# A change to a kernel

A Trainium2 kernel in raw Bass. Each change is traced through the code before it is run; then its result is given, and at the end why.

## The inputs

From the reference program:

~~~python
kernel_name = 'mk_vit_tower_cls_d1_tok_img768_r4_8ad60f'
~~~

The reference program's inputs, by name, type and shape:

~~~text
x: float32 [64, 3, 224, 224]
cls_tok: float32 [1, 1, 192]
L0_tok_W: float32 [192, 768]
L0_tok_b: float32 [192]
L0_attn_W_in: float32 [192, 768]
L0_attn_conv_w: float32 [4, 384, 384]
L0_attn_conv_b: float32 [384]
L0_attn_W_x: float32 [384, 32]
L0_attn_W_dt: float32 [384, 384]
L0_attn_b_dt: float32 [384]
L0_attn_A_log: float32 [384, 16]
L0_attn_D: float32 [384]
L0_attn_W_out: float32 [384, 192]
L0_attn_gamma: float32 [192]
L0_attn_beta: float32 [192]
L0_ffn_switch_w: float32 [192, 8]
L0_ffn_switch_b: float32 [8]
L0_ffn_w1: float32 [8, 192, 768]
L0_ffn_b1: float32 [8, 768]
L0_ffn_w2: float32 [8, 768, 192]
L0_ffn_b2: float32 [8, 192]
~~~

## The kernel

This version passes the check below. Parts that the changes do not touch are left out, as marked.

~~~python
from contextlib import ExitStack
import concourse.bass as bass
from concourse import mybir
F32 = mybir.dt.float32
I32 = mybir.dt.int32
BF16 = mybir.dt.bfloat16
U32 = mybir.dt.uint32
ALU = mybir.AluOpType
ACT = mybir.ActivationFunctionType
AX = mybir.AxisListType
ds = bass.ds
P = 128
IMAGES = 64
PAIRS = IMAGES // 2
PATCHES = 196
L = PATCHES + 1
TOK = IMAGES * L
N2 = 2 * L
H0 = 99
HSTEP = L - H0
DIM = 192
DLO = DIM - P
PD = 768
KP = PD // P
INNER = 384
MB = INNER // P
NS = 16
# ... lines 28 to 33 left out
COLS = 2 * IMAGES
# ... lines 35 to 44 left out
FOLDED = range(6)
SUMS = NS - len(FOLDED)
C_ON_POOL = (0, 2, 4, 6, 8, 10)
C_ON_DVE = tuple(s for s in range(NS) if s not in C_ON_POOL)
PIECES = (0, 2, 3)
POOL_SET = 8 + 2 * GRING
def need(eng, sem, count):
    if not isinstance(count, int) or count > 0:
        eng.wait_ge(sem, count)
def sums_until(s):
    return s + 1 - sum(1 for k in FOLDED if 2 * k <= s)
def build(nc, x, cls_tok, tok_w, tok_b, w_inx, w_zlo, w_zhi, conv_w, conv_b, w_x, w_dt, b_dt, a_log, d_skip, w_out, gamma,
# ... lines 57 to 60 left out
    with ExitStack() as ctx:
        def sb(name, shape, dt=F32):
            return ctx.enter_context(nc.sbuf_tensor(name, shape, dt))
        def sem(name):
            return ctx.enter_context(nc.semaphore(name))
        ident = sb("ident", [P, P])
        wtok = sb("wtok", [P, KP, DIM])
        v_lo = sb("v_lo", [P, TAPS, INNER])
        v_hi = sb("v_hi", [P, 2, INNER])
        wz_lo = sb("wz_lo", [P, INNER])
        wz_hi = sb("wz_hi", [DLO, INNER])
        wx = sb("wx", [P, MB, 4, 2 * NS])
        pick = sb("pick", [P, 2 * NS, P], BF16)
        wdt = sb("wdt", [P, MB, INNER])
        wout = sb("wout", [P, MB, DIM])
# ... lines 76 to 81 stand in the diff
        bet = sb("bet", [H0, DIM])
        sww_lo = sb("sww_lo", [P, E])
        sww_hi = sb("sww_hi", [DLO, E])
# ... lines 85 to 91 stand in the diff
            for k in shape:
                n *= k
            v = arena[0:parts, at[0]:at[0] + n]
            at[0] += n + n % 2
            if len(shape) == 2:
                v = v.rearrange("p (a b) -> p a b", a=shape[0])
            elif len(shape) == 3:
                v = v.rearrange("p (a b c) -> p a b c", a=shape[0], b=shape[1])
            elif len(shape) == 4:
                v = v.rearrange("p (a b c d) -> p a b c d", a=shape[0], b=shape[1], c=shape[2])
            return v
        patches = carve(P, KP, 2, L)
# ... lines 104 to 108 left out
        xz = [carve(P, 2 * MB, N2) for _ in range(2)]
        spv = carve(P, MB, N2)
        spe = carve(P, MB, N2)
        spl = carve(P, MB, N2)
        spt = carve(P, MB, N2)
        delta = [carve(P, MB, N2) for _ in range(2)]
        du = [carve(P, MB, N2) for _ in range(2)]
        bcf = carve(P, N2)
        c_copy = [carve(P, N2) for _ in C_ON_POOL]
        bc3 = [carve(P, L).bitcast(BF16) for _ in range(2)]
        y = carve(P, MB, N2)
        decay = [carve(P, MB, 2, L) for _ in range(A_BUFS)]
        hb_at = at[0]
        hb = [carve(P, MB, N2) for _ in range(B_BUFS)]
        rows = [carve(H0, 4, 2 * DIM) for _ in range(2)]
        h2_lo = carve(P, 4, H0)
        h2_hi = carve(DLO, 4, H0)
# ... lines 126 to 129 left out
        raw_taps = arena[:, hb_at:hb_at + TAPS * MB * INNER].rearrange("p (t k n) -> p t k n", t=TAPS, k=MB)
        raw_win = y.rearrange("p a b -> p (a b)")[:, 0:MB * DIM].rearrange("p (k n) -> p k n", k=MB)
        a_end = at[0]
        at[0] = 0
# ... lines 134 to 151 left out
        before = carve(H0, H0)
# ... lines 153 to 171 left out
        wp = [carve(P, FF + KF * DIM + KF) for _ in range(2)]
        w1h = [carve(DLO, FF) for _ in range(2)]
        b2r = [carve(P, DIM) for _ in range(2)]
        g_lo = [carve(P, TS) for _ in range(2)]
        g_hi = [carve(DLO, TS) for _ in range(2)]
# ... lines 177 to 183 stand in the diff
        ps_k = pb[5:7]
        ps_t = pb[7]
        ps_g = pb[3:5]
        s_const = sem("consts_landed")
        s_taps = sem("raw_taps_landed")
# ... lines 189 to 196 left out
        s_tokmm = sem("tok_product_done")
        s_hres = sem("residual_copied")
        s_h = sem("h_ready")
# ... lines 200 to 207 left out
        s_gev = sem("front_product_copied")
        s_x = sem("x_ready")
        s_z = sem("z_ready")
        s_bcrest = sem("bc_rest_ready")
        s_bcmid = sem("bc_second_part_ready")
        s_bc3 = sem("bc_parts_ready")
        s_bb = sem("b_spread")
        s_cb = sem("c_spread")
        s_spa = sem("softplus_abs")
        s_spe = sem("softplus_exp")
# ... lines 218 to 224 stand in the diff
        s_bx = sem("bx_ready")
        s_scan = sem("scan_done")
        s_mul = sem("hc_ready")
        s_mulp = sem("hc_by_gpsimd_ready")
        s_cc = sem("c_copied")
# ... lines 230 to 232 left out
        s_ysum = sem("state_sum_done")
        s_yev = sem("y_ready")
        s_ysz = sem("y_gated")
        s_opmm = sem("out_product_done")
# ... lines 237 to 283 left out
        BC, DT, Z = MB, MB + 1, 2 * MB + 1
        def bank(t):
            return ps_k[t - Z] if Z <= t < Z + 2 else ps_t
        def o_tile(c):
            return ps_k[c // 2][0:H0, (c % 2) * DIM:(c % 2 + 1) * DIM]
# ... lines 289 to 300 left out
        def _(sp):
            for dst, src in (
                (wtok[:, :, :], tok_w), (wz_lo[:, :], w_zlo), (wz_hi[:, :], w_zhi), (wdt[:, :, :], w_dt),
                (wout[:, :, :], w_out), (cb[:, :], conv_b), (bdt[:, :], b_dt), (dsk[:, :], d_skip), (neg_a[:, :, :], a_log),
                (tok_bias[:, 0, :], tok_b.partition_broadcast(H0)), (tok_bias[:, 1, :], tok_b.partition_broadcast(H0)),
# ... lines 306 to 308 left out
            ):
                sp.dma_start(dst, src).then_inc(s_const, 16)
# ... lines 311 to 313 left out
            sp.dma_start(tok_bias[0:1, 0, :], cls_tok).then_inc(s_clsrow, 16)
            def load_patches(n):
                need(sp, s_tokmm, 2 * n)
                sp.dma_start(patches[:, :, :, 1:L], x[ds(n, 1)].rearrange("o p k b n -> (o p) k b n")
                             if not isinstance(n, int) else x[n]).then_inc(s_patch, 16)
            def store_rows(n, r):
                sp.wait_ge(s_rows, n + 1)
                t = rows_dram[ds(n * N2, N2), :].rearrange("(b t) d -> t b d", b=2)
# ... lines 322 to 334 left out
            with sp.Fori(4, PAIRS - 3, 2) as i:
                body(i, 0, True)
                body(i + 1, 1, True)
            body(PAIRS - 2, 0, False)
            body(PAIRS - 1, 1, False)
            store_rows(PAIRS - 1, 1)
# ... lines 341 to 365 left out
            for r in range(2):
                sp.wait_ge(s_stored[r], 16 * PAIRS)
# ... lines 368 to 370 left out
        def _(pool):
            pool.memset(ident[:, :], 0.0).then_inc(s_pool0, 1)
            pool.memset(minus_half[:, :], -0.5).then_inc(s_pool0, 1)
            pool.wait_ge(s_pool0, 2)
            pool.affine_select(out=ident[:, :], in_=ident[:, :], compare_op=ALU.not_equal, fill=1.0, base=0,
                               pattern=[[-1, P]], channel_multiplier=1).then_inc(s_pool0, 1)
            def rstd(n, which):
                s_in, mv, rs, nb, s_out = ((s_ve1, mv1, rs1, nb1, s_rs1), (s_ve2, mv2, rs2, nb2, s_rs2),
                                           (s_ve3, mv3, rs3, nb3, s_rs3))[which - 1]
                pool.wait_ge(s_in, n + 1)
                pool.tensor_tensor(rs[:, :], mv[:, :, 1], minus_half[0:H0, :], ALU.pow).then_inc(s_pow[which - 1], 1)
                pool.wait_ge(s_pow[which - 1], n + 1)
                pool.tensor_tensor(nb[:, :], mv[:, :, 0], rs[:, :], ALU.mult).then_inc(s_out, 1)
            def times_c(n, s):
                x = C_ON_POOL.index(s)
                pool.wait_ge(s_scan, NS * n + s + 1)
                pool.wait_ge(s_cc, len(C_ON_POOL) * n + x + 1)
# ... lines 388 to 393 stand in the diff
                a, b = hb[2 * k % B_BUFS], hb[(2 * k + 1) % B_BUFS]
                pool.tensor_tensor(b[:, :, :], a[:, :, :], b[:, :, :], ALU.add).then_inc(s_fold, 1)
            def apply_gamma(n, r):
                pool.wait_ge(s_onorm, n + 1)
                v = rows[r][:, :, 0:DIM]
                pool.tensor_tensor(v, v, gam[:, :].unsqueeze(1).to_broadcast([H0, 4, DIM]), ALU.mult).then_inc(s_gam, 1)
            def gate_y(n, r):
                pool.wait_ge(s_yev, MB * (n + 1))
                pool.wait_ge(s_z, n + 1)
                pool.tensor_tensor(y[:, :, :], y[:, :, :], xz[r][:, MB:2 * MB, :], ALU.mult).then_inc(s_ysz, 1)
            def add_beta(n):
                pool.wait_ge(s_hres, n + 1)
                pool.tensor_tensor(hres[:, :, :], hres[:, :, :], bet[:, :].unsqueeze(1).to_broadcast([H0, 4, DIM]),
                                   ALU.add).then_inc(s_hbeta, 1)
            def add_residual(n, r):
                pool.wait_ge(s_gam, n + 1)
# ... lines 410 to 417 stand in the diff
                pool.tensor_tensor(du[r][:, :, :], delta[r][:, :, :], xz[r][:, 0:MB, :], ALU.mult).then_inc(s_du, 1)
            def body(i, r, front, tokens):
                back = not isinstance(i, int) or i >= 1
                o = 1 - r
                for j in range(NS):
                    if back:
# ... lines 424 to 426 left out
                            add_beta(i - 1)
                        if j == 5:
                            rstd(i - 1, 2)
                        if j == 6:
                            apply_gamma(i - 1, o)
# ... lines 432 to 452 stand in the diff
                body(i, 0, True, True)
                body(i + 1, 1, True, True)
            body(PAIRS - 2, 0, True, False)
            body(PAIRS - 1, 1, False, False)
            n = PAIRS - 1
            gate_y(n, 1)
            add_beta(n)
            rstd(n, 2)
            apply_gamma(n, 1)
            add_residual(n, 1)
            rstd(n, 3)
            pool.wait_ge(s_stored[0], 16 * PAIRS)
            pool.wait_ge(s_stored[1], 16 * PAIRS)
            pool.wait_ge(s_lg, PAIRS)
# ... lines 467 to 531 left out
        def _(act):
# ... lines 533 to 535 left out
            act.activation(neg_a[:, :, :], neg_a[:, :, :], ACT.Copy, scale=-1.0).then_inc(s_nega, 1)
            def decays(n, r, s):
                b = s % A_BUFS
                if s == 0:
                    act.wait_ge(s_delta, n + 1)
                need(act, s_scan, NS * n + s - A_BUFS + 1)
                for m in range(MB):
# ... lines 543 to 548 stand in the diff
                act.activation(hres[:, :, :], h[r][:, :, :], ACT.Copy).then_inc(s_hres, 1)
            def normalise(n, dst, src, rs, nb, s_rs, s_out):
                act.wait_ge(s_rs, n + 1)
                for c in range(4):
                    ins = act.activation(dst(c), src(c), ACT.Identity, scale=rs[:, c:c + 1], bias=nb[:, c:c + 1])
                ins.then_inc(s_out, 1)
# ... lines 555 to 563 left out
            def copy_front_t(n, b):
# ... lines 565 to 567 left out
                act.activation(t_lo[:, b, 1:L + 1], ps_k[b][:, 0:L], ACT.Copy)
                act.activation(t_hi[0:DLO, b, 1:L + 1], ps_k[b][0:DLO, L:2 * L], ACT.Copy)
                act.activation(t_hi[DLO:P, b, 0:L], ps_k[b][0:DLO, L:2 * L], ACT.Copy).then_inc(s_trf_copied, 1)
            def copy_c(n, s):
                x = C_ON_POOL.index(s)
                act.wait_ge(s_cb, NS * n + s + 1)
                need(act, s_mulp, len(C_ON_POOL) * (n - 1) + x + 1)
                act.activation(c_copy[x], ps_c[:, 0:N2], ACT.Copy).then_inc(s_cc, 1)
            def copy_product(n, r, t):
                act.wait_ge(s_gmm, 10 * n + t + 1)
                src = bank(t)[:, 0:N2]
                if t < BC:
                    if t == 0:
                        need(act, s_yev, MB * (n - 1))
                        need(act, s_du, n - 1)
                    ins = act.activation(xz[r][:, t, :], src, ACT.Identity, bias=cb[:, t:t + 1])
                elif t == BC:
                    need(act, s_cb, NS * (n - 1))
                    need(act, s_bc3, n)
                    act.activation(bcf, src, ACT.Copy)
                    ins = act.activation(bc3[r], src, ACT.Copy)
                elif t < Z:
# ... lines 590 to 602 stand in the diff
            def silu_z(n, r):
                act.wait_ge(s_gev, 10 * (n + 1))
                act.activation(xz[r][:, MB:2 * MB, :], xz[r][:, MB:2 * MB, :], ACT.Silu).then_inc(s_z, 1)
            def softplus(n):
                act.wait_ge(s_gev, 10 * n + Z)
                act.activation(spe[:, :, :], spe[:, :, :], ACT.Exp, scale=-1.0).then_inc(s_spe, 1)
                act.wait_ge(s_spe, n + 1)
                act.activation(spl[:, :, :], spe[:, :, :], ACT.Ln, bias=1.0).then_inc(s_spl, 1)
            def copy_back_t(n, b):
# ... lines 612 to 614 left out
                act.activation(h2_lo[:, 2 * b:2 * b + 2, :], ps_t[:, 0:2 * H0], ACT.Copy)
                act.activation(h2_hi[:, 2 * b:2 * b + 2, :], ps_t[0:DLO, 2 * H0:4 * H0], ACT.Copy).then_inc(s_trb_copied, 1)
            def body(i, r, front, tokens):
                back = not isinstance(i, int) or i >= 1
                o = 1 - r
                n = i + 1
                for j in range(NS):
                    if j == 0:
                        copy_product(i, r, Z + 2)
                        if front:
                            copy_front_t(n, 0)
                            copy_front_t(n, 1)
                    if front:
                        for t in {2: (0,), 5: (1,), 7: (2,), 9: (BC,), 10: (DT,), 11: (DT + 1,), 12: (DT + 2,),
                                  14: (Z,), 15: (Z + 1,)}.get(j, ()):
# ... lines 630 to 641 stand in the diff
                        row_norm(i - 1, o)
                    if back and j == 13:
                        copy_back_t(i - 1, 0)
                    if back and j == 13:
                        copy_back_t(i - 1, 1)
                    if j in C_ON_POOL:
                        copy_c(i, j)
                    if j + LEAD < NS:
                        decays(i, r, j + LEAD)
                    elif front:
                        decays(n, o, j + LEAD - NS)
# ... lines 653 to 665 stand in the diff
                decays(0, 0, s)
            for i in range(4):
                body(i, i % 2, True, True)
            with act.Fori(4, PAIRS - 3, 2) as i:
                body(i, 0, True, True)
# ... lines 671 to 676 stand in the diff
            copy_back_t(PAIRS - 1, 1)
            act.wait_ge(s_exin, 1)
            act.activation(ex, ex, ACT.Exp).then_inc(s_exout, 1)
            def tile_copies(k, r):
                act.wait_ge(s_mtr, k + 1)
                need(act, s_m1, KF * (k - 1))
                act.activation(g_lo[r], ps_t[:, 0:TS], ACT.Copy)
                act.activation(g_hi[r], ps_t[0:DLO, TS:2 * TS], ACT.Copy).then_inc(s_mtc, 1)
            def gelus(k, r):
                b1 = wp[r][:, FF + KF * DIM:]
                need(act, s_m2, 2 * (k - 1))
                for f in range(KF):
                    act.wait_ge(s_m1, KF * k + f + 1)
                    act.activation(hid[r][:, f, :], (ps_y + ps_g[0:1])[f % 4][:, 0:TS], ACT.Gelu,
                                   bias=b1[:, f:f + 1]).then_inc(s_hid, 1)
# ... lines 692 to 702 left out
        def _(pe):
            pe.wait_ge(s_taps, 32)
            n = 0
            for k in range(TAPS):
                for lo, m in ((0, P), (P, DLO)):
# ... lines 708 to 714 left out
            def tok(n, b, first, last):
                if first == 0:
                    if b == 0:
                        pe.wait_ge(s_patch, 16 * (n + 1))
                    need(pe, s_trf_copied, 2 * n)
# ... lines 720 to 727 stand in the diff
                if b == 0:
                    pe.wait_ge(s_hn, n + 1)
                need(pe, s_gev, 10 * (n - 1) + Z + 1 + b)
                for f in (1, 0):
                    c = f * HSTEP
                    pe.transpose(ps_k[b][:, c:c + H0], hn[:, 2 * b + f, 0:P], ident[0:H0, 0:H0])
                    mm = pe.transpose(ps_k[b][0:DLO, L + c:L + c + H0], hn[:, 2 * b + f, P:DIM], ident[0:H0, 0:H0])
                mm.then_inc(s_trf, 1)
            def product(n, r, t, first=0, last=6):
                o = bank(t)
                if first == 0:
                    if t == 0:
                        pe.wait_ge(s_trf_copied, 2 * (n + 1))
                    if t == BC:
                        pe.wait_ge(s_x, n + 1)
                    if t in (Z, Z + 1):
                        need(pe, s_h, min(n + 2, PAIRS) if isinstance(n, int) else n + 2)
                    elif t == Z + 2:
                        need(pe, s_lg, n - 1)
                        pe.wait_ge(s_gev, 10 * n + Z)
                    else:
                        need(pe, s_gev, 10 * n + t)
                if t < BC:
                    c = slice(t * P, (t + 1) * P)
                    for k in range(first, last):
                        if k < TAPS:
                            mm = pe.matmul(o[:, 0:N2], v_lo[:, k, c], t_lo[:, :, k:k + L], start=(k == 0), stop=False)
                        else:
                            k2 = k - TAPS
                            mm = pe.matmul(o[:, 0:N2], v_hi[:, k2, c], t_hi[:, :, 2 * k2:2 * k2 + L], start=False,
                                           stop=(k2 == 1))
                elif t == BC:
                    for k in range(MB):
                        mm = pe.matmul(o[:, 0:N2], wx[:, k].rearrange("p c n -> p (c n)"), xz[r][:, k, :], start=(k == 0),
                                       stop=(k == MB - 1))
                elif t < Z:
                    for k in range(MB):
                        mm = pe.matmul(o[:, 0:N2], wdt[:, k, (t - DT) * P:(t - DT + 1) * P], xz[r][:, k, :],
                                       start=(k == 0), stop=(k == MB - 1))
                else:
                    c = slice((t - Z) * P, (t - Z + 1) * P)
                    pe.matmul(o[:, 0:N2], wz_lo[:, c], t_lo[:, :, 1:L + 1], start=True, stop=False)
                    mm = pe.matmul(o[:, 0:N2], wz_hi[:, c], t_hi[0:DLO, :, 1:L + 1], start=False, stop=True)
                if last == 6:
                    mm.then_inc(s_gmm, 1)
            def spread_b(n, r, s):
                if s == 0:
                    pe.wait_ge(s_bc3, n + 1)
                need(pe, s_bx, NS * n + s)
                pe.matmul(ps_b[:, 0:N2], pick[:, s, :], bc3[r], start=True, stop=True).then_inc(s_bb, 1)
            def spread_c(n, r, s):
                c_used(pe, n if s else n - 1, (s - 1) % NS)
                pe.matmul(ps_c[:, 0:N2], pick[:, NS + s, :], bc3[r], start=True, stop=True).then_inc(s_cb, 1)
            def state_sum(n, s):
                if sums_until(s) == 1:
                    need(pe, s_yev, MB * n)
                if s // 2 in FOLDED:
                    pe.wait_ge(s_fold, len(FOLDED) * n + s // 2 + 1)
                else:
                    c_applied(pe, n, s)
                for m in range(MB):
# ... lines 789 to 794 stand in the diff
                    if isinstance(n, int) and n >= PAIRS - 2:
                        pe.wait_ge(s_gev, 10 * PAIRS)
                        pe.wait_ge(s_onorm, n)
                    else:
                        pe.wait_ge(s_trf_copied, 2 * (n + 3))
                for f in range(2):
                    c = b * L + f * HSTEP
                    for k in range(MB):
                        mm = pe.matmul(ps_k[b][0:H0, f * DIM:(f + 1) * DIM], y[:, k, c:c + H0], wout[:, k, :],
                                       start=(k == 0), stop=(k == MB - 1))
                mm.then_inc(s_opmm, 1)
            def back_t(n, r, b):
                if b == 0:
                    pe.wait_ge(s_rows, n + 1)
                    pe.wait_ge(s_gev, min(10 * (n + 2) + Z, 10 * PAIRS) if isinstance(n, int) else 10 * (n + 2) + Z)
                need(pe, s_trb_copied, 2 * n + b)
                for f in range(2):
                    src = rows[r][:, 2 * b + f, DIM:2 * DIM]
                    pe.transpose(ps_t[:, f * H0:(f + 1) * H0], src[:, 0:P], ident[0:H0, 0:H0])
                    mm = pe.transpose(ps_t[0:DLO, (2 + f) * H0:(3 + f) * H0], src[:, P:DIM], ident[0:H0, 0:H0])
# ... lines 815 to 822 left out
            def body(i, r, front, tokens):
                back = not isinstance(i, int) or i >= 1
                o = 1 - r
                n = i + 1
                for j in range(NS):
                    if back and j == 2:
                        out_product(i - 1, 0)
                    if back and j == 3:
                        out_product(i - 1, 1)
                    if back and j == 14:
                        router(i - 1)
                    if front:
                        for args in {0: ((0, 0, 3),), 1: ((0, 3, 6),), 2: ((1, 0, 1),), 3: ((1, 1, 2),), 4: ((1, 2, 6),),
                                     5: ((2, 0, 3),), 6: ((2, 3, 6),), 8: ((BC,),), 9: ((DT,),), 10: ((DT + 1,),),
                                     11: ((DT + 2,),), 13: ((Z,),), 14: ((Z + 1,),), 15: ((Z + 2,),)}.get(j, ()):
                            product(n, o, *args)
                    if tokens:
# ... lines 840 to 842 left out
                    if back and j == 12:
                        back_t(i - 1, o, 0)
                    if back and j == 13:
                        back_t(i - 1, o, 1)
                    if tokens and j == 15:
                        front_t(i + 2, 0)
                        front_t(i + 2, 1)
                    if j + 2 < NS:
                        spread_b(i, r, j + 2)
                    elif front:
                        spread_b(n, o, j + 2 - NS)
                    if j + 1 < NS:
                        spread_c(i, r, j + 1)
                    elif front:
                        spread_c(n, o, 0)
                    if j >= 2 and j % 2 == 0 and j // 2 - 1 in FOLDED:
# ... lines 859 to 864 stand in the diff
            pe.wait_ge(s_vcopy, VPROD + 2)
            tok(0, 0, 0, 2 * KP)
            tok(0, 1, 0, 2 * KP)
            front_t(0, 0)
            front_t(0, 1)
            tok(1, 0, 0, 2 * KP)
            tok(1, 1, 0, 2 * KP)
# ... lines 872 to 880 left out
            with pe.Fori(4, PAIRS - 3, 2) as i:
                body(i, 0, True, True)
                body(i + 1, 1, True, True)
            body(PAIRS - 2, 0, True, False)
            body(PAIRS - 1, 1, False, False)
            n = PAIRS - 1
# ... lines 887 to 891 left out
            def rank(src):
                for half in range(2):
                    v = src.rearrange("p e c -> p (e c)")[:, half * 512:(half + 1) * 512]
                    pe.matmul(ps_k[half][0:H0, :], before, v, start=True, stop=True)
                    mm = pe.matmul(ps_g[half][0:H0, :], every, v, start=True, stop=True)
                mm.then_inc(s_ranked, 1)
            pe.wait_ge(s_pool0, 3 + POOL_SET + 2)
            pe.wait_ge(s_lg, PAIRS)
            pe.wait_ge(s_ohr, 1)
            rank(oh)
            with pe.Fori(0, BISECT, 1) as t:
                pe.wait_ge(s_cnt, t + 1)
                pe.matmul(ps_y[0][0:H0, 0:E], every, cnt, start=True, stop=True).then_inc(s_bis, 1)
            pe.wait_ge(s_cnt, BISECT + 1)
            pe.matmul(ps_y[0][0:H0, 0:E], every, cnt, start=True, stop=True).then_inc(s_bis, 1)
            pe.wait_ge(s_tie, 1)
            rank(sel)
            def tile_t(k, g):
                pe.wait_ge(s_gat[g], 64 * ((k - g) // GRING + 1) if isinstance(k, int) else 64 // GRING * (k - g) + 64)
                need(pe, s_mtc, k)
                for f in range(2):
                    pe.transpose(ps_t[:, f * P:(f + 1) * P], grow[g][:, f, DIM:DIM + P], ident[:, :])
                    mm = pe.transpose(ps_t[0:DLO, TS + f * P:TS + (f + 1) * P], grow[g][:, f, DIM + P:2 * DIM], ident[:, :])
                mm.then_inc(s_mtr, 1)
            def hidden(k, r):
                pe.wait_ge(s_w[r], 48 * ((k - r) // 2 + 1) if isinstance(k, int) else 24 * (k - r) + 48)
                pe.wait_ge(s_mtc, k + 1)
                for f in range(KF):
                    o = (ps_y + ps_g[0:1])[f % 4][:, 0:TS]
                    need(pe, s_hid, KF * k + f - 3)
                    c = slice(f * P, (f + 1) * P)
                    pe.matmul(o, wp[r][:, c], g_lo[r], start=True, stop=False)
                    pe.matmul(o, w1h[r][:, c], g_hi[r], start=False, stop=True).then_inc(s_m1, 1)
            def expert_out(k, r):
                w2 = wp[r][:, FF:FF + KF * DIM].rearrange("p (f d) -> p f d", f=KF)
                need(pe, s_mbias, k)
                for f in range(2):
                    for c in range(KF):
                        if f == 0:
                            pe.wait_ge(s_hid, KF * k + c + 1)
                        mm = pe.matmul(ps_k[f][:, 0:DIM], hid[r][:, c, f * P:(f + 1) * P], w2[:, c, :], start=(c == 0),
# ... lines 933 to 947 left out
        def _(dve):
# ... lines 949 to 951 left out
            for b in range(A_BUFS):
                ins = dve.memset(decay[b][:, :, :, 0:1], 0.0)
            ins.then_inc(s_dve0, 1)
            n = 0
            for k in range(TAPS):
# ... lines 957 to 960 left out
                o = v_hi[0:DLO, k // 2, :] if k % 2 == 0 else v_hi[DLO:P, k // 2, :]
                dve.tensor_copy(o, ps_g[n % 2][0:DLO, 0:INNER]).then_inc(s_vcopy, 1)
                n += 1
            dve.wait_ge(s_const, 16 * CONSTS)
            dve.wait_ge(s_clsrow, 16)
            dve.memset(rows[0][:, :, :], 0.0).then_inc(s_vcopy, 1)
            dve.memset(rows[1][:, :, :], 0.0).then_inc(s_vcopy, 1)
            dve.memset(pick[:, :, :], 0.0).then_inc(s_pick, 1)
            dve.wait_ge(s_pool0, 3)
# ... lines 970 to 984 stand in the diff
                for c in range(4):
                    ins = dve.bn_stats(st[:, c, :], src(c))
                ins.then_inc(s_st, 1)
                dve.wait_ge(s_clsrow, 16)
                dve.wait_ge(s_st, n + 1)
                for c in range(4):
                    ins = dve.bn_aggr(mv[:, c, :], st[:, c, :])
                ins.then_inc(s_mv, 1)
                dve.wait_ge(s_mv, n + 1)
# ... lines 994 to 1000 stand in the diff
                    dve.wait_ge(s_du, n + 1)
                dve.wait_ge(s_bb, NS * n + s + 1)
                u, m = (s - B_BUFS, n) if s >= B_BUFS else (s - B_BUFS + NS, n - 1)
                if u % 2 == 0 and u // 2 in FOLDED:
                    need(dve, s_fold, len(FOLDED) * m + u // 2 + 1)
                else:
                    need(dve, s_ysum, SUMS * m + sums_until(u))
                dve.tensor_tensor(hb[s % B_BUFS][:, :, :], du[r][:, :, :],
                                  ps_b[:, 0:N2].unsqueeze(1).to_broadcast([P, MB, N2]), ALU.mult).then_inc(s_bx, 1)
            def scan(n, s):
                b, a = s % B_BUFS, s % A_BUFS
                dve.wait_ge(s_a, NS * n + s + 1)
                dve.wait_ge(s_bx, NS * n + s + 1)
                v = hb[b].rearrange("p m t -> p (m t)")
                dve.tensor_tensor_scan(v, decay[a].rearrange("p m b t -> p (m b t)"), v, 0.0, ALU.mult,
                                       ALU.add).then_inc(s_scan, 1)
            def times_c(n, s):
                dve.wait_ge(s_scan, NS * n + s + 1)
# ... lines 1019 to 1041 stand in the diff
            def row_stats(n, r):
                stats(n, lambda c: rows[r][:, c, 0:DIM], st3, mv3, s_h2, s_st3, s_mv3, s_ve3)
            def take_logits(n):
                dve.wait_ge(s_lgmm, n + 1)
                dve.tensor_tensor(logits[:, ds(4 * n, 4), :], ps_t[0:H0, 0:4 * E].rearrange("p (c e) -> p c e", c=4),
                                  swb[:, :].unsqueeze(1).to_broadcast([H0, 4, E]), ALU.add).then_inc(s_lg, 1)
            def softplus_t(n):
# ... lines 1049 to 1064 stand in the diff
                for j in range(NS):
                    scan(i, j)
                    if j + 1 < NS:
                        bx(i, r, j + 1)
                    elif front:
                        bx(i + 1, o, 0)
# ... lines 1071 to 1079 stand in the diff
                            row_stats(i - 1, o)
# ... lines 1081 to 1100 stand in the diff
            with dve.Fori(4, PAIRS - 3, 2) as i:
                body(i, 0, True, True)
                body(i + 1, 1, True, True)
# ... lines 1104 to 1111 stand in the diff
            steps = [0]
            def link(ins):
                steps[0] += 1
                ins.then_inc(s_d, 1)
                dve.wait_ge(s_d, steps[0])
            def by_column(v):
                return v.unsqueeze(1).to_broadcast([H0, E, COLS])
            def by_expert(v):
                return v.unsqueeze(2).to_broadcast([H0, E, COLS])
            def last(v):
                return v.unsqueeze(2).to_broadcast([H0, COLS, E])
            dve.wait_ge(s_stored[0], 16 * PAIRS)
            dve.wait_ge(s_stored[1], 16 * PAIRS)
            dve.wait_ge(s_pool0, 3 + POOL_SET + 2)
            dve.wait_ge(s_lg, PAIRS)
            link(dve.tensor_reduce(exv, logits[:, :, :], AX.X, ALU.max))
            dve.tensor_tensor(ex, logits[:, :, :], last(exv), ALU.subtract).then_inc(s_exin, 1)
            dve.wait_ge(s_exout, 1)
            link(dve.tensor_reduce(exv, ex, AX.X, ALU.max))
            link(dve.tensor_reduce(rsum, ex, AX.X, ALU.add))
            link(dve.reciprocal(rsum, rsum))
            link(dve.tensor_tensor(prob, exv, rsum, ALU.mult))
            sel_c = sel.rearrange("p e c -> p (e c)").rearrange("p (c e) -> p c e", e=E)
            link(dve.tensor_tensor(sel_c, ex, last(exv), ALU.is_ge))
            link(dve.tensor_tensor(sel_c, sel_c, weights8.unsqueeze(1).to_broadcast([H0, COLS, E]), ALU.mult))
            link(dve.tensor_reduce(vmax, sel_c, AX.X, ALU.max))
            link(dve.tensor_tensor(oh, sel_c.rearrange("p c e -> p e c"), by_column(vmax), ALU.is_equal))
            link(dve.tensor_tensor(oh, oh, by_column(valid), ALU.mult))
            dve.tensor_tensor(member, oh, by_column(prob), ALU.mult).then_inc(s_ohr, 1)
            def ranks(times):
                dve.wait_ge(s_ranked, times)
                for e in range(E):
                    c = (e % 4) * COLS
                    ins = dve.tensor_tensor_scan(tot[:, e, :], one_cols, ps_g[e // 4][0:H0, c:c + COLS], 0.0, ALU.mult,
                                                 ALU.add)
                link(ins)
                for half in range(2):
                    v = slice(half * 4, half * 4 + 4)
                    ins = dve.tensor_tensor(place[:, v, :], tot[:, v, :], ps_g[half][0:H0, :].rearrange(
                        "p (e c) -> p e c", e=4), ALU.subtract)
                link(ins)
                for half in range(2):
                    v = slice(half * 4, half * 4 + 4)
                    ins = dve.tensor_tensor(place[:, v, :], place[:, v, :], ps_k[half][0:H0, :].rearrange(
                        "p (e c) -> p e c", e=4), ALU.add)
                link(ins)
# ... lines 1158 to 1160 left out
            link(dve.tensor_scalar(n_e, n_e, float(TS - 1), None, ALU.add))
# ... lines 1162 to 1164 left out
            link(dve.tensor_tensor_scan(tile_end, one_cols[:, 0:E], tiles_e, 0.0, ALU.mult, ALU.add))
            link(dve.tensor_tensor(base_e, tile_end, tiles_e, ALU.subtract))
            link(dve.tensor_scalar(base_e, base_e, float(TS), None, ALU.mult))
            link(dve.tensor_tensor(place, place, by_expert(base_e), ALU.add))
            link(dve.tensor_tensor(place, place, oh, ALU.mult))
            link(dve.tensor_reduce(destf, place.rearrange("p e c -> p c e"), AX.X, ALU.add))
# ... lines 1171 to 1175 left out
            link(dve.scalar_tensor_tensor(out=destf, in0=destf, scalar=float(SC), in1=vmax, op0=ALU.mult, op1=ALU.add))
            link(dve.tensor_scalar(vmax, valid, -65536.0, 65536.0, ALU.mult, ALU.add))
            link(dve.tensor_tensor(destf, destf, vmax, ALU.add))
            link(dve.tensor_copy(desti, destf))
            link(dve.tensor_tensor(tile_cmp, tile_no.unsqueeze(2).to_broadcast([1, TILES, E]),
                                   tile_end[0:1, :].unsqueeze(1).to_broadcast([1, TILES, E]), ALU.is_ge))
            link(dve.tensor_reduce(tile_no, tile_cmp, AX.X, ALU.add))
# ... lines 1183 to 1196 left out
            def halve(t):
                c = [base + PER * t]
                def chain(ins):
                    c[0] = c[0] + 1
                    ins.then_inc(s_d, 1)
                    dve.wait_ge(s_d, c[0])
                chain(dve.tensor_tensor(mid_t, lo_t, hi_t, ALU.add))
                chain(dve.tensor_scalar(mid_t, mid_t, 0.5, None, ALU.mult))
                chain(dve.tensor_tensor(sel, member, by_expert(mid_t), ALU.is_ge))
                dve.tensor_reduce(cnt, sel, AX.X, ALU.add).then_inc(s_cnt, 1)
                dve.wait_ge(s_bis, t + 1)
                total = ps_y[0][0:H0, 0:E]
                dve.scalar_tensor_tensor(out=lo_c, in0=total, scalar=float(CAP), in1=mid_t, op0=ALU.is_ge, op1=ALU.mult)
                chain(dve.scalar_tensor_tensor(out=hi_c, in0=total, scalar=float(CAP), in1=mid_t, op0=ALU.is_ge,
                                               op1=ALU.add))
# ... lines 1212 to 1223 left out
            dve.tensor_reduce(cnt, sel, AX.X, ALU.add).then_inc(s_cnt, 1)
            dve.wait_ge(s_bis, BISECT + 1)
            link(dve.tensor_scalar(room, ps_y[0][0:H0, 0:E], -1.0, float(CAP), ALU.mult, ALU.add))
            link(dve.tensor_tensor(sel, member, by_expert(lo_t), ALU.is_equal))
            dve.tensor_tensor(sel, sel, oh, ALU.mult).then_inc(s_tie, 1)
            ranks(2)
            link(dve.tensor_tensor(place, place, by_expert(room), ALU.is_lt))
            link(dve.tensor_tensor(place, place, sel, ALU.mult))
            link(dve.tensor_tensor(sel, member, by_expert(lo_t), ALU.is_gt))
            link(dve.tensor_tensor(place, place, sel, ALU.add))
            link(dve.tensor_reduce(vmax, place.rearrange("p e c -> p c e"), AX.X, ALU.add))
            link(dve.tensor_tensor(gates[:, :, 0], prob, vmax, ALU.mult))
            link(dve.tensor_scalar(vmax, vmax, -1.0, 1.0, ALU.mult, ALU.add))
            dve.tensor_tensor(gates[:, :, 1], prob, vmax, ALU.mult).then_inc(s_gate, 1)
# ... lines 1238 to 1244 left out
            def kept_input(k, g, r):
                dve.wait_ge(s_gat[g], 64 * ((k - g) // GRING + 1) if isinstance(k, int) else 64 // GRING * (k - g) + 64)
                for f in range(2):
                    ins = dve.scalar_tensor_tensor(out=mt[r][:, f, :], in0=grow[g][:, f, DIM:2 * DIM],
                                                   scalar=ggate[g][:, f, 1:2], in1=grow[g][:, f, 0:DIM], op0=ALU.mult,
                                                   op1=ALU.add)
                ins.then_inc(s_keepx, 1)
            def finish(k, g, r):
# ... lines 1253 to 1255 left out
                for f in range(2):
                    dve.wait_ge(s_m2, 2 * k + f + 1)
                    ins = dve.tensor_tensor(mo[r][:, f, :], ps_k[f][:, 0:DIM], b2r[r], ALU.add)
                ins.then_inc(s_mbias, 1)
                dve.wait_ge(s_mbias, k + 1)
                dve.wait_ge(s_keepx, k + 1)
                for f in range(2):
                    ins = dve.scalar_tensor_tensor(out=mo[r][:, f, :], in0=mo[r][:, f, :], scalar=ggate[g][:, f, 0:1],
                                                   in1=mt[r][:, f, :], op0=ALU.mult, op1=ALU.add)
                ins.then_inc(s_mo[g], 1)
# ... lines 1266 to 1280 left out
def kernel(x, cls_tok, L0_tok_W, L0_tok_b, L0_attn_W_in, L0_attn_conv_w, L0_attn_conv_b, L0_attn_W_x, L0_attn_W_dt,
# ... lines 1282 to 1299 left out
    xt = a(x).reshape(PAIRS, 2, 3, side, 16, side, 16).transpose(0, 2, 4, 6, 1, 3, 5)
    xt = xt.reshape(PAIRS, KP, P, 2, PATCHES).transpose(0, 2, 1, 3, 4)
    arrays = {
        "x": xt,
        "cls_tok": a(cls_tok).reshape(1, DIM),
        "tok_w": blocks(a(L0_tok_W).T, KP),
# ... lines 1306 to 1332 left out
~~~

## The check

Each version is built for the chip and then run in the instruction-level simulator with its race detector on. The run must end, and the outputs must be finite and agree with the reference within bounds. A version can fail by a data race, a semaphore race, a deadlock, NaN or inf, wrong values, a read of memory that it has not written, or a refusal by the build. The simulator fills memory that was never written with NaN and refuses most reads of bytes that still belong to an earlier tile.

## Change 1, to the kernel above

~~~diff
--- before.py
+++ after.py
@@ -76,6 +76,7 @@
         cb = sb("cb", [P, MB])
         bdt = sb("bdt", [P, MB])
         dsk = sb("dsk", [P, MB])
+        skip_diag = sb("skip_diag", [P, MB, P])
         neg_a = sb("neg_a", [P, MB, NS])
         tok_bias = sb("tok_bias", [H0, 2, DIM])
         gam = sb("gam", [H0, DIM])
@@ -85,7 +86,7 @@
         swb = sb("swb", [H0, E])
         minus_half = sb("minus_half", [P, 4])
         logits = sb("logits", [H0, COLS, E])
-        arena = sb("arena", [P, 42500])
+        arena = sb("arena", [P, 38200])
         at = [0]
         def carve(parts, *shape):
             n = 1
@@ -177,7 +178,7 @@
         hid = [carve(P, KF, TS) for _ in range(2)]
         mo = [carve(P, 2, DIM) for _ in range(2)]
         mt = [carve(P, 2, DIM) for _ in range(2)]
-        assert max(a_end, at[0]) <= 42500, (a_end, at[0])
+        assert max(a_end, at[0]) <= 38200, (a_end, at[0])
         pb = [ctx.enter_context(nc.psum_tensor(f"bank{i}", [P, 512], F32)) for i in range(8)]
         ps_y = pb[0:3]
         ps_b, ps_c = pb[3:5]
@@ -218,7 +219,7 @@
         s_spt = sem("softplus_rounded")
         s_spc = sem("softplus_rest")
         s_spl = sem("softplus_ln")
-        s_spd = sem("softplus_sum")
+        s_spd = sem("softplus_e_added")
         s_delta = sem("delta_ready")
         s_du = sem("du_ready")
         s_a = sem("decay_ready")
@@ -388,6 +389,9 @@
                 v = hb[s % B_BUFS]
                 pool.tensor_tensor(v[:, :, :], v[:, :, :], c_copy[x].unsqueeze(1).to_broadcast([P, MB, N2]),
                                    ALU.mult).then_inc(s_mulp, 1)
+            def rest_bc(n, r):
+                pool.wait_ge(s_gev, 10 * n + BC + 1)
+                pool.tensor_tensor(bcf, bcf, bc3[r], ALU.subtract).then_inc(s_bcrest, 1)
             def fold(n, k):
                 c_applied(pool, n, 2 * k)
                 c_applied(pool, n, 2 * k + 1)
@@ -410,8 +414,11 @@
                 pool.wait_ge(s_hbeta, n + 1)
                 pool.tensor_tensor(rows[r][:, :, 0:DIM], rows[r][:, :, 0:DIM], hres[:, :, :], ALU.add).then_inc(s_h2, 1)
             def softplus_rest(n):
+                pool.wait_ge(s_spe, n + 1)
+                pool.tensor_tensor(spv[:, :, :], spv[:, :, :], spe[:, :, :], ALU.add).then_inc(s_spd, 1)
                 pool.wait_ge(s_spt, n + 1)
-                pool.tensor_tensor(spt[:, :, :], spe[:, :, :], spt[:, :, :], ALU.subtract).then_inc(s_spc, 1)
+                pool.wait_ge(s_spd, n + 1)
+                pool.tensor_tensor(spv[:, :, :], spv[:, :, :], spt[:, :, :], ALU.subtract).then_inc(s_spc, 1)
             def make_du(n, r):
                 pool.wait_ge(s_delta, n + 1)
                 need(pool, s_bx, NS * (n - 1))
@@ -432,21 +439,24 @@
                             add_residual(i - 1, o)
                         if j == 8:
                             rstd(i - 1, 3)
+                    if front and j == 9:
+                        rest_bc(i + 1, o)
                     if front and j == 13:
                         softplus_rest(i + 1)
                     if j in C_ON_POOL:
                         times_c(i, j)
+                    if front and j == 13:
+                        make_du(i + 1, o)
                     if tokens and j == 13:
                         rstd(i + 2, 1)
-                    if front and j == 13:
-                        make_du(i + 1, o)
                     if j % 2 and j // 2 in FOLDED:
                         fold(i, j // 2)
             pool.wait_ge(s_dve0, CLEAR)
             rstd(0, 1)
-            rstd(1, 1)
+            rest_bc(0, 0)
             softplus_rest(0)
             make_du(0, 0)
+            rstd(1, 1)
             for i in range(4):
                 body(i, i % 2, True, True)
             with pool.Fori(4, PAIRS - 3, 2) as i:
@@ -543,6 +553,18 @@
                     d = delta[r][:, m, :].rearrange("p (b t) -> p b t", b=2)[:, :, 1:L]
                     ins = act.activation(decay[b][:, m, :, 1:L], d, ACT.Exp, scale=neg_a[:, m, s:s + 1])
                 ins.then_inc(s_a, 1)
+            def take_y(n):
+                act.wait_ge(s_ysum, SUMS * (n + 1))
+                need(act, s_opmm, 2 * n)
+                for m in range(MB):
+                    act.activation(y[:, m, :], ps_y[m][:, 0:N2], ACT.Copy).then_inc(s_yev, 1)
+            def embed(n, r, b):
+                need(act, s_hres, n - 1)
+                act.wait_ge(s_tokmm, 2 * n + b + 1)
+                ins = act.activation(h[r][:, 2 * b:2 * b + 2, :], ps_k[b][0:H0, 0:2 * DIM].rearrange(
+                    "p (f d) -> p f d", f=2), ACT.Copy)
+                if b:
+                    ins.then_inc(s_h, 1)
             def copy_residual(n, r):
                 need(act, s_h2, n)
                 act.wait_ge(s_h, n + 1)
@@ -590,13 +612,16 @@
                     m = t - DT
                     if m == 0:
                         need(act, s_delta, n)
-                    act.activation(spv[:, m, :], src, ACT.Identity, bias=bdt[:, m:m + 1])
+                    act.activation(spv[:, m, :], src, ACT.Relu, bias=bdt[:, m:m + 1])
                     ins = act.activation(spe[:, m, :], src, ACT.Abs, bias=bdt[:, m:m + 1])
                 else:
                     if t == Z:
                         need(act, s_ysz, n - 1)
                     ins = act.activation(xz[r][:, MB + t - Z, :], src, ACT.Copy)
                 ins.then_inc(s_gev, 1)
+            def middle_bc(n, r):
+                act.wait_ge(s_bcrest, n + 1)
+                act.activation(bc3[r][DLO:P], bcf[DLO:P], ACT.Copy).then_inc(s_bcmid, 1)
             def silu_x(n, r):
                 act.wait_ge(s_gev, 10 * n + BC)
                 act.activation(xz[r][:, 0:MB, :], xz[r][:, 0:MB, :], ACT.Silu).then_inc(s_x, 1)
@@ -630,12 +655,18 @@
                             copy_product(n, o, t)
                         if j == 7:
                             silu_x(n, o)
+                        if j == 11:
+                            middle_bc(n, o)
                         if j == 12:
                             softplus(n)
+                    if tokens and j in (11, 12):
+                        embed(i + 2, r, j - 11)
                     if j == 7:
                         silu_z(i, r)
                     if j == 9:
                         copy_residual(i, r)
+                    if back and j == 1:
+                        take_y(i - 1)
                     if back and j == 6:
                         out_norm(i - 1, o)
                     if back and j == 9:
@@ -653,13 +684,18 @@
                     if tokens and j == 14:
                         front_norm(i + 2, r)
             act.wait_ge(s_dve0, CLEAR)
+            embed(0, 0, 0)
+            embed(0, 0, 1)
             front_norm(0, 0)
             copy_front_t(0, 0)
             copy_front_t(0, 1)
+            embed(1, 1, 0)
+            embed(1, 1, 1)
             for t in range(Z + 2):
                 if t == BC:
                     silu_x(0, 0)
                 copy_product(0, 0, t)
+            middle_bc(0, 0)
             softplus(0)
             front_norm(1, 1)
             for s in range(LEAD):
@@ -671,6 +707,7 @@
                 body(i + 1, 1, True, True)
             body(PAIRS - 2, 0, True, False)
             body(PAIRS - 1, 1, False, False)
+            take_y(PAIRS - 1)
             out_norm(PAIRS - 1, 1)
             row_norm(PAIRS - 1, 1)
             copy_back_t(PAIRS - 1, 0)
@@ -720,8 +757,11 @@
                     need(pe, s_onorm, n - 2)
                 for a in range(first, last):
                     f, c = a // KP, a % KP
+                    if c == 0:
+                        pe.matmul(ps_k[b][0:H0, f * DIM:(f + 1) * DIM], ident[0:H0, 0:H0], tok_bias[:, f, :], start=True,
+                                  stop=False)
                     mm = pe.matmul(ps_k[b][0:H0, f * DIM:(f + 1) * DIM], patches[:, c, b, f * HSTEP:f * HSTEP + H0],
-                                   wtok[:, c, :], start=(c == 0), stop=(c == KP - 1))
+                                   wtok[:, c, :], start=False, stop=(c == KP - 1))
                 if last == 2 * KP:
                     mm.then_inc(s_tokmm, 1)
             def front_t(n, b):
@@ -789,6 +829,9 @@
                     mm = pe.matmul(ps_y[m][:, 0:N2], ident[:, :], hb[s % B_BUFS][:, m, :], start=(sums_until(s) == 1),
                                    stop=(s == NS - 1))
                 mm.then_inc(s_ysum, 1)
+            def skip_term(r):
+                for m in range(MB):
+                    pe.matmul(ps_y[m][:, 0:N2], skip_diag[:, m, :], xz[r][:, m, :], start=False, stop=False)
             def out_product(n, b):
                 if b == 0:
                     pe.wait_ge(s_ysz, n + 1)
@@ -859,6 +902,8 @@
                         state_sum(i, j - 1)
                     if j // 2 not in FOLDED:
                         state_sum(i, j)
+                    if j == 13:
+                        skip_term(r)
             pe.wait_ge(s_const, 16 * CONSTS)
             pe.wait_ge(s_pool0, 3)
             pe.wait_ge(s_dve0, CLEAR)
@@ -970,15 +1015,10 @@
             dve.wait_ge(s_pick, 1)
             for q in PIECES:
                 v = slice(q * 2 * NS, (q + 1) * 2 * NS)
-                ins = dve.tensor_copy(pick[v, :, :], ident[v, v].unsqueeze(2).to_broadcast([2 * NS, 2 * NS, P]))
+                dve.tensor_copy(pick[v, :, :], ident[v, v].unsqueeze(2).to_broadcast([2 * NS, 2 * NS, P]))
+            for m in range(MB):
+                ins = dve.tensor_scalar(skip_diag[:, m, :], ident[:, :], dsk[:, m:m + 1], None, ALU.mult)
             ins.then_inc(s_dve0, 1)
-            def embed(n, r):
-                need(dve, s_hres, n - 1)
-                for b in range(2):
-                    dve.wait_ge(s_tokmm, 2 * n + b + 1)
-                    ins = dve.tensor_tensor(h[r][:, 2 * b:2 * b + 2, :], ps_k[b][0:H0, 0:2 * DIM].rearrange(
-                        "p (f d) -> p f d", f=2), tok_bias[:, :, :], ALU.add)
-                ins.then_inc(s_h, 1)
             def stats(n, src, st, mv, s_in, s_st, s_mv, s_ve):
                 if s_in is not None:
                     dve.wait_ge(s_in, n + 1)
@@ -994,7 +1034,6 @@
                 dve.tensor_scalar(mv[:, :, 0], mv[:, :, 0], -1.0, None, ALU.mult)
                 dve.tensor_scalar(mv[:, :, 1], mv[:, :, 1], EPS, None, ALU.add).then_inc(s_ve, 1)
             def front_stats(n, r):
-                embed(n, r)
                 stats(n, lambda c: h[r][:, c, :], st1, mv1, s_h, s_st1, s_mv1, s_ve1)
             def bx(n, r, s):
                 if s == 0:
@@ -1019,23 +1058,10 @@
                 dve.wait_ge(s_cb, NS * n + s + 1)
                 dve.tensor_tensor(hb[s % B_BUFS][:, :, :], hb[s % B_BUFS][:, :, :],
                                   ps_c[:, 0:N2].unsqueeze(1).to_broadcast([P, MB, N2]), ALU.mult).then_inc(s_mul, 1)
-            def split_bc(n, r, step):
-                half, last = slice(DLO, P), slice(P - 2 * NS, P)
-                if step == 0:
-                    dve.wait_ge(s_gev, 10 * n + BC + 1)
-                    dve.tensor_tensor(bcf[half], bcf[half], bc3[r][half], ALU.subtract).then_inc(s_bcrest, 1)
-                elif step == 1:
-                    dve.wait_ge(s_bcrest, n + 1)
-                    dve.tensor_copy(bc3[r][half], bcf[half]).then_inc(s_bcmid, 1)
-                else:
-                    dve.wait_ge(s_bcmid, n + 1)
-                    dve.tensor_tensor(bc3[r][last], bcf[last], bc3[r][last], ALU.subtract).then_inc(s_bc3, 1)
-            def take_y(n, r, m):
-                dve.wait_ge(s_ysum, SUMS * (n + 1))
-                if m == 0:
-                    need(dve, s_opmm, 2 * n)
-                dve.scalar_tensor_tensor(out=y[:, m, :], in0=xz[r][:, m, :], scalar=dsk[:, m:m + 1],
-                                         in1=ps_y[m][:, 0:N2], op0=ALU.mult, op1=ALU.add).then_inc(s_yev, 1)
+            def last_bc(n, r):
+                v = slice(P - 2 * NS, P)
+                dve.wait_ge(s_bcmid, n + 1)
+                dve.tensor_tensor(bc3[r][v], bcf[v], bc3[r][v], ALU.subtract).then_inc(s_bc3, 1)
             def out_stats(n):
                 dve.wait_ge(s_opmm, 2 * (n + 1))
                 stats(n, o_tile, st2, mv2, None, s_st2, s_mv2, s_ve2)
@@ -1049,16 +1075,11 @@
                 dve.wait_ge(s_spe, n + 1)
                 need(dve, s_delta, n)
                 dve.tensor_scalar(spt[:, :, :], spe[:, :, :], 1.0, -1.0, ALU.add, ALU.add).then_inc(s_spt, 1)
-            def softplus_sum(n, r):
+            def make_delta(n, r):
                 dve.wait_ge(s_spl, n + 1)
-                dve.scalar_tensor_tensor(out=spv[:, :, :].rearrange("p a b -> p (a b)"),
-                                         in0=spv[:, :, :].rearrange("p a b -> p (a b)"), scalar=0.0,
-                                         in1=spl[:, :, :].rearrange("p a b -> p (a b)"), op0=ALU.max,
-                                         op1=ALU.add).then_inc(s_spd, 1)
-                dve.wait_ge(s_spd, n + 1)
                 dve.wait_ge(s_spc, n + 1)
                 need(dve, s_a, NS * (n - 1))
-                dve.tensor_tensor(delta[r][:, :, :], spv[:, :, :], spt[:, :, :], ALU.add).then_inc(s_delta, 1)
+                dve.tensor_tensor(delta[r][:, :, :], spv[:, :, :], spl[:, :, :], ALU.add).then_inc(s_delta, 1)
             def body(i, r, front, tokens):
                 back = not isinstance(i, int) or i >= 1
                 o = 1 - r
@@ -1071,9 +1092,6 @@
                     if j in C_ON_DVE:
                         times_c(i, j)
                     if back:
-                        if j == 0:
-                            for m in range(MB):
-                                take_y(i - 1, o, m)
                         if j == 4:
                             out_stats(i - 1)
                         if j == 7:
@@ -1081,20 +1099,19 @@
                         if j == 14:
                             take_logits(i - 1)
                     if front:
-                        if 9 <= j < 12:
-                            split_bc(i + 1, o, j - 9)
+                        if j == 11:
+                            last_bc(i + 1, o)
                         if j == 12:
                             softplus_t(i + 1)
                         if j == 13:
-                            softplus_sum(i + 1, o)
-                    if tokens and j == 12:
+                            make_delta(i + 1, o)
+                    if tokens and j == 13:
                         front_stats(i + 2, r)
             front_stats(0, 0)
             front_stats(1, 1)
-            for step in range(3):
-                split_bc(0, 0, step)
+            last_bc(0, 0)
             softplus_t(0)
-            softplus_sum(0, 0)
+            make_delta(0, 0)
             bx(0, 0, 0)
             for i in range(4):
                 body(i, i % 2, True, True)
@@ -1104,8 +1121,6 @@
             body(PAIRS - 2, 0, True, False)
             body(PAIRS - 1, 1, False, False)
             n = PAIRS - 1
-            for m in range(MB):
-                take_y(n, 1, m)
             out_stats(n)
             row_stats(n, 1)
             take_logits(n)
~~~

### Trace

1. The diff, hunk by hunk.
- New SBUF tensor `skip_diag` [128, 3, 128] fp32; `arena` and its assert go from 42500 to 38200 words; `s_spd` is relabelled.
- Pool: new `rest_bc` (`bcf`, `bc3`, `s_bcrest`); `softplus_rest` rewritten on `spv` (`s_spd`, `s_spc`); body and prologue reordered.
- ACT: new `take_y` (`ps_y` to `y`, `s_yev`), `embed` (`ps_k` to `h`, `s_h`), `middle_bc` (`s_bcmid`); `spv` written with Relu; calls placed at j = 11, 12, 1.
- PE: bias matmul in `tok`; `skip_term` into `ps_y` at j = 13.
- DVE: fills `skip_diag`; loses `embed`, `take_y`, two steps of `split_bc`; `make_delta`; `front_stats` moves to j = 13.

2. Space. Does the assert on 38200 hold? N2 = 394, MB*N2 = 1182. Printed first-phase carves: `patches` 2364, `xz` 4728, four softplus buffers 4728, `delta` and `du` 4728, `bcf` 394, `c_copy` 2364, `bc3` 396, `y` 1182, `rows` 3072, `h2` 792: 24748 words, plus 1182*(A_BUFS + B_BUFS). Those constants and carve lines 104-108, 126-129 are left out, so the total cannot be formed. SBUF use falls by 17200 bytes and grows by 1536.

3. Operands. Pool's `rest_bc` and `softplus_rest` touch SBUF only; the PSUM copies sit on ACT. `skip_term` is fp32 on both sides with N = 394 ≤ 512. `skip_diag` is written by DVE before `s_dve0`, after `s_const` and `s_pool0 >= 3`; PE waits `s_dve0 >= CLEAR` first. `copy_product` t = BC writes `bcf` and `bc3[r]` on all partitions, so the widened subtraction reads written bytes.

4. Values. `delta = relu + spe - spt + spl`, the same sum as before. `last_bc` equals old step 2, and rows 0-63 of `bcf` are not read after `rest_bc`. In `tok`, the bias matmul has `start=True` for f = 0, six accumulations follow, then f = 1 starts. The Trainium skill, PSUM — Partial Sum Buffer, states that such a start clears bits, not data, so the finished f = 0 columns survive. `skip_term` at j = 13 falls after the first `state_sum` (s = 1) and before the `stop` at s = 15.

5. The `spv`, `bc` and `h` chains.
- `spv`: Pool waits `s_spe >= n+1`; that Exp waited `s_gev >= 10n+Z`, so the Relu writes are covered to the extent of the existing pair pattern. The second Pool op waits `s_spd`; DVE waits `s_spc`; the next write waits `s_delta >= n`.
- `bc3`: `s_gev`, `s_bcrest`, `s_bcmid`, `s_bc3` chain writer to reader; the rewrite waits `need(act, s_bc3, n)`.
- `h`: `s_h` rises on the b = 1 copy; `stats` waits `s_h >= n+1`, and `product` Z waits `s_h >= n+2` before reusing `ps_k`. One increment per pair, as before.

6. Does the new order form a cycle? Body i, n = i+1.
- ACT j = 11: `copy_product(DT+1)`, `middle_bc` needs `rest_bc` (Pool j = 9), which needs ACT j = 9. Pool j = 9 follows `times_c(i, 8)`, fed by `copy_c(i, 8)` at ACT j = 8. Open path.
- `embed(i+2, r, 0)` needs `s_hres >= i+1` (own j = 9) and `tok`; the `tok` schedule, lines 840-842, is left out.
- ACT j = 1 `take_y(i-1)` needs PE's last sums of body i-1, which need only `copy_c` and `decays` issued earlier. PE's `state_sum(i, 1)` at j = 2 waits `s_yev >= 3i`, met by ACT j = 1.
- Prologue: ACT `embed(0)`, `front_norm(0)`, copies, `embed(1)`, products, `middle_bc(0)`, `softplus(0)`, `front_norm(1)`. Pool's `rstd(1, 1)` follows `make_du(0)`, which needs DVE `make_delta(0)`, which needs `softplus(0)`, issued before `front_norm(1)`. No cycle appears in the printed lines.

7. Waits removed with DVE `take_y`. It read `xz[r][:, m]` and raised `s_yev`; `copy_product` t = 0 guards the rewrite with `need(act, s_yev, MB*(n-1))`. The reader is now `skip_term` in PE body i, without an increment. The rewrite of `xz[r]` is for n = i+2 and needs `s_yev >= 3(i+1)`, i.e. `take_y(i)`, which waited `s_ysum >= 10(i+1)`, raised by `state_sum(i, 15)` after `skip_term`. The Trainium skill, TensorE: Matmul & The Clock Gate, states that matmuls end in program order, which closes it. The read side: PE waited `s_x >= i+1` at `product` BC earlier. The write of `y` is guarded by `s_opmm >= 2n`, and `out_product` waited `s_ysz`, covering `gate_y`.

8. Does anything lean on DVE having passed `s_tokmm` or `s_ysum`? `stats(1)` now waits `s_h`, which implies `s_tokmm`. `bx` waits `s_ysum` or `s_fold` itself. For s = 0..B_BUFS-1, u = 16 - B_BUFS + s; those waits stay unchanged.

9. Reuse of `st1`, `mv1`, `rs1`, `nb1` in the prologue. `front_stats(1)` writes `mv1` after `s_h >= 2`; ACT's `embed(1)` follows `front_norm(0)`, which waited `s_rs1 >= 1`, so Pool's reads of `mv1` are done. `rstd(1, 1)` overwrites `rs1` after `s_ve1 >= 2`; `embed(1)` follows `copy_front_t(0)`, whose wait is left out, behind PE's `front_t(0)`, which waited `s_hn >= 1`. In the loop, `front_stats(i+2)` waits `s_h >= i+3` from ACT, issued after `front_norm(i+1)` waited `s_rs1 >= i+2`. Ordered.

10. `du` guard. `make_du(n)` rewrites `du[r]` after `s_bx >= 16(n-1)`, unchanged. `softplus_t(n)` rewrites `spt` after `s_delta >= n`, which followed `s_spc`. `spe` is rewritten after `s_delta >= n`, which follows Pool's read through `s_spd` and `s_spc`.

11. Can an increment race a wait? `s_yev` gets three ACT increments per pair, waited at multiples of 3, all from one FIFO queue. `s_spd` is raised and waited on Pool alone. On `ps_k` banks: `embed(n, 0)` reads bank 5 while `tok(n, 1)` writes bank 6, different banks. `tok(n)` waits `s_trf_copied >= 2n` and `s_onorm >= n-2`. In the prologue `tok(1)` overwrites `ps_k` after `front_t(0)`, which waited `s_hn >= 1`, downstream of `s_h >= 1`.

12. Weighing. No printed line yields a certain race, cycle or wrong value. The remaining risks are the 38200 assert, whose total cannot be formed, and the left-out `tok` schedule. The riskiest new access is `skip_term` reading `xz[r]` with no increment of its own; it is closed by `act.wait_ge(s_ysum, SUMS * (n + 1))` in `take_y` together with `need(act, s_yev, MB * (n - 1))`. The version is expected to pass.

Verdict before the run: it passes the check (chance of passing: 66 in 100).

### Result

The version passed the check.

## Why change 1 passed

A near version failed with a data race:

~~~text
RaceCondition: Serialization hazard (Pool instruction with Q7 core 0 reading SBUF partitions 96-111 then Pool instruction with Q7 core 6 reading SBUF partitions 96-111): the earlier instruction is Pool instruction #13 and engine Pool is only synchronized with Pool instructions through #12 when the current instruction issues; two Q7 cores both reading, or both writing, the same 16 SBUF partitions at the same time can corrupt data and hang the Pool engine (seen on trn2 hardware). Make the Pool engine wait for the earlier instruction's completion before it issues the current one.
Earlier instruction:
[cut]
~~~

From that version to this one (the hunks that bear on the fault; 6 others are left out):

~~~diff
--- before.py
+++ after.py
@@ -391,15 +390,7 @@
                 pool.tensor_tensor(v[:, :, :], v[:, :, :], c_copy[x].unsqueeze(1).to_broadcast([P, MB, N2]),
                                    ALU.mult).then_inc(s_mulp, 1)
-            def split_bc(n, r, step):
-                half, last = slice(DLO, P), slice(P - 2 * NS, P)
-                if step == 0:
-                    pool.wait_ge(s_gev, 10 * n + BC + 1)
-                    pool.tensor_tensor(bcf[half], bcf[half], bc3[r][half], ALU.subtract).then_inc(s_bcrest, 1)
-                elif step == 1:
-                    pool.wait_ge(s_bcrest, n + 1)
-                    pool.tensor_copy(bc3[r][half], bcf[half]).then_inc(s_bcmid, 1)
-                else:
-                    pool.wait_ge(s_bcmid, n + 1)
-                    pool.tensor_tensor(bc3[r][last], bcf[last], bc3[r][last], ALU.subtract).then_inc(s_bc3, 1)
+            def rest_bc(n, r):
+                pool.wait_ge(s_gev, 10 * n + BC + 1)
+                pool.tensor_tensor(bcf, bcf, bc3[r], ALU.subtract).then_inc(s_bcrest, 1)
             def fold(n, k):
                 c_applied(pool, n, 2 * k)
@@ -449,6 +440,6 @@
                         if j == 8:
                             rstd(i - 1, 3)
-                    if front and 9 <= j < 12:
-                        split_bc(i + 1, o, j - 9)
+                    if front and j == 9:
+                        rest_bc(i + 1, o)
                     if front and j == 13:
                         softplus_rest(i + 1)
@@ -463,6 +454,5 @@
             pool.wait_ge(s_dve0, CLEAR)
             rstd(0, 1)
-            for step in range(3):
-                split_bc(0, 0, step)
+            rest_bc(0, 0)
             softplus_rest(0)
             make_du(0, 0)
@@ -630,4 +620,7 @@
                     ins = act.activation(xz[r][:, MB + t - Z, :], src, ACT.Copy)
                 ins.then_inc(s_gev, 1)
+            def middle_bc(n, r):
+                act.wait_ge(s_bcrest, n + 1)
+                act.activation(bc3[r][DLO:P], bcf[DLO:P], ACT.Copy).then_inc(s_bcmid, 1)
             def silu_x(n, r):
                 act.wait_ge(s_gev, 10 * n + BC)
@@ -1063,4 +1059,8 @@
                 dve.tensor_tensor(hb[s % B_BUFS][:, :, :], hb[s % B_BUFS][:, :, :],
                                   ps_c[:, 0:N2].unsqueeze(1).to_broadcast([P, MB, N2]), ALU.mult).then_inc(s_mul, 1)
+            def last_bc(n, r):
+                v = slice(P - 2 * NS, P)
+                dve.wait_ge(s_bcmid, n + 1)
+                dve.tensor_tensor(bc3[r][v], bcf[v], bc3[r][v], ALU.subtract).then_inc(s_bc3, 1)
             def out_stats(n):
                 dve.wait_ge(s_opmm, 2 * (n + 1))
~~~

The weak place was GpSimd's new `rest_bc` beside its Pool neighbours. It runs `pool.tensor_tensor(bcf, bcf, bc3[r], ALU.subtract)` on all 128 partitions, although only rows 64-127 of the remainder are used afterwards. The partial slices go elsewhere: `bc3[r][DLO:P]` to ScalarE in `middle_bc`, partitions 96-127 to VectorE in `last_bc`.

The rule comes from the message: two Q7 cores reading, or writing, the same 16 partitions in Pool instructions with no wait between them are refused. The near version put `bc3[r][last]` (96-127) on Pool. The message shows core 0 serving partitions 96-111, which fits an operand starting at 96, then core 6 on the same partitions. The pair is likely step 2 of `split_bc` and the full-width `spv + spe` in `softplus_rest`, which waits only `s_spe`, never `s_bc3`.

In the kernel before the change these slices ran on VectorE, so no Q7 core was involved. With `rest_bc` starting at partition 0, each core stays on its own 16 partitions.

The message covers read against read. The message says that the fault was seen on trn2 hardware; this kernel was run in the simulator only.

The trace in hindsight. The forecast was right. It got there without testing the main risk. Step 3 cleared `rest_bc` because it touches "SBUF only" and reads written bytes; its start partition and its unsynchronised Pool neighbours were never compared, and for `bc3` step 5 followed only the semaphores. Steps 6, 7 and 9 carried the rest: no wait cycle, and `skip_term`'s read of `xz[r]` closed by `s_ysum` and `s_yev`.

One sentence of step 6 is too narrow, though its conclusion holds: PE's last sums of body i-1 do not need "only `copy_c` and `decays`" from ScalarE. With `tokens`, `front_t(i + 1, 0)` and `front_t(i + 1, 1)` stand before `state_sum(i - 1, 15)` in PE's stream and wait for `s_hn` and `s_gev`; ScalarE issues the `front_norm` and `copy_product` calls that raise them at j = 14 and 15 of body i-1, before `take_y(i - 1)`.

Steps 2, 6 and 9 rested on left-out lines: the arena total, the `tok` schedule and the wait in `copy_front_t`. The pass settles, for the simulator, that 38200 words suffice and that the `tok` schedule forms no cycle with `embed`.

To carry over. When an elementwise op moves to GpSimd, compare its start partition with that of the Pool instructions before and after it. A slice that starts above partition 0 next to a full-width instruction needs a completion wait or an explicit drain between the two where both read, or both write, the slice's partitions, even when they share no tensor.
